# A change to a kernel

A Trainium2 kernel in raw Bass. Each change is traced through the code before it is run; then its result is given, and at the end why.

## The inputs

From the reference program:

~~~python
kernel_name = 'mk_prb_d1_jaxref_r4_b799e8'
~~~

The reference program's inputs, by name, type and shape:

~~~text
L0_attn_x: float32 [16, 1024, 256]
L0_attn_Wq: float32 [256, 256]
L0_attn_bq: float32 [256]
L0_attn_Wk: float32 [256, 256]
L0_attn_bk: float32 [256]
L0_attn_Wv: float32 [256, 256]
L0_attn_bv: float32 [256]
L0_attn_Wo: float32 [256, 256]
L0_attn_bo: float32 [256]
L0_attn_token_positions: int32 [512]
L0_ffn_W_fc: float32 [1024, 256]
L0_ffn_W_proj: float32 [256, 1024]
~~~

## The kernel

This version passes the check below. Parts that the changes do not touch are left out, as marked.

~~~python
from contextlib import ExitStack
import numpy as np
import concourse.bass as bass
from concourse import mybir
F32, F32R, BF16, I32 = mybir.dt.float32, mybir.dt.float32r, mybir.dt.bfloat16, mybir.dt.int32
ALU, ACT, AX = mybir.AluOpType, mybir.ActivationFunctionType, mybir.AxisListType
P = 128
B, S, D = 16, 1024, 256
H, DK, F = 16, 16, 1024
NF = DK // 2
THETA, LN_EPS, SCALE = 10000.0, 1e-5, 1.0 / DK ** 0.5
BETA, THRESHOLD, STEPS = 0.9, 1.0, 5
NT = S // P
G = 512
NG = S // G
KD = D // P
NFT = F // P
NTILE = H // 2
NQUAD = H // 4
VW = DK + 1
BOUND_HALF = 131 / 256
GAP_LIMIT = 64.0 / SCALE
MASKED = -1e30
UNITS = [(0, 0), (3, 0), (2, 0), (1, 0), (0, 1), (7, 1), (6, 1), (5, 1), (4, 1), (1, 1), (2, 1), (3, 1)]
assert sorted(UNITS) == [(kt, g) for kt in range(NT) for g in range(NG) if (g + 1) * G > kt * P]
NU = len(UNITS)
NUNIT = NQUAD * NU
GROUP_END = [n for n in range(NU) if n + 1 == NU or UNITS[n + 1][1] != UNITS[n][1]]
DIAG = [kt // (G // P) == g for kt, g in UNITS]
ND = sum(DIAG)
LAG = 2
NPB = 3
NSLOT = 2
def first_query(kt, g):
    return max(kt * P, g * G)
def width(n):
    kt, g = UNITS[n % NU]
    return (g + 1) * G - first_query(kt, g)
def diag_before(n):
    return n // NU * ND + sum(DIAG[:n % NU])
NFC = NG * NFT
FRONT = 5
MLP_END = NUNIT - 4
def mlp_halves():
    items = [item for i in range(FRONT, NFC) for item in ((0, i), (1, i - 1))] + [(1, NFC - 1)]
    halves = [(c, i, half) for c, i in items for half in range(2)]
    share = [width(n) + P if n < MLP_END else 0 for n in range(NUNIT + LAG)]
    total, done, steps, taken = sum(share), 0, [], 0
    for n in range(NUNIT + LAG):
        done += share[n]
        upto = len(halves) * done // total
        steps.append(halves[taken:upto])
        taken = upto
    return steps
def spike_thresholds():
    f = np.float32
    def count(y):
        mem, spikes = f(0), 0
        for _ in range(STEPS):
            reset = f(mem - f(THRESHOLD) > 0)
            mem = f(f(f(BETA) * mem + y) - reset * f(THRESHOLD))
            spikes += bool(mem - f(THRESHOLD) > 0)
        return spikes
    edges = []
    for n in range(1, STEPS + 1):
        lo, hi = f(0), f(2)
        while np.nextafter(lo, hi) < hi:
            mid = f((lo + hi) / f(2))
            mid = mid if lo < mid < hi else np.nextafter(lo, hi)
            lo, hi = (lo, mid) if count(mid) >= n else (mid, hi)
        edges.append(float(lo))
    return edges
def layer_kernel(nc, x, wqk, bqk, wv, bv, wfc, wproj, wo, bo, tables, consts, out):
    edges = spike_thresholds()
    with ExitStack() as ctx:
        KB = 1024
        def here():
            return (nc.sbuf_base + 31) // 32 * 32
        arena_at = here()
        ctx.enter_context(nc.sbuf_tensor("arena", [P, 32 * KB // 4], F32))
        def shared(name, shape, dt, at):
            return nc.alloc_sbuf_tensor_at(name, shape, dt, offset=arena_at + at)
        def sb(name, shape, dt=F32):
            return ctx.enter_context(nc.sbuf_tensor(name, shape, dt))
# ... lines 85 to 88 left out
        xn_at = here()
        xn = sb("xn", [P, NT, D])
        squares = nc.alloc_sbuf_tensor_at("squares", [P, 4, 2, G], BF16, offset=xn_at)
        h_sq_at = here()
        h_sq = sb("h_sq", [P, G])
        h_hi, h_lo = ([sb(f"{n}{i}", [P, G], F32R) for i in range(2)] for n in ("h_hi", "h_lo"))
        count = sb("count", [P, G], BF16)
        q_stack = sb("q_stack", [P, NTILE, S], F32R)
# ... lines 97 to 108 left out
        attn = sb("attn", [P, KD, S])
        numer_at = here()
        numer = sb("numer", [P, S])
        shift = nc.alloc_sbuf_tensor_at("shift", [H, S], F32R, offset=numer_at)
        own_qk = nc.alloc_sbuf_tensor_at("own_qk", [P, NG, 2, G], BF16, offset=numer_at)
        denom = sb("denom", [64, P])
        recip_at = here()
# ... lines 116 to 119 left out
            nc.alloc_sbuf_tensor_at(n, shape, F32, offset=at) for n, shape, at in (
                ("wqk_in", [P, KD, 4 * P], recip_at), ("wv_in", [P, KD, D], h_sq_at),
                ("wfc_in", [P, KD, F], resid_at), ("wproj_in", [P, NFT, D], attn_at)))
        const = sb("const", [P, 2 * P + 3 * H])
        ident, causal = const[:, 0:P], const[:, P:2 * P]
        sel = sb("sel", [P, 3, H], BF16)
        bqk_sb, neg_bqk = sb("bqk_sb", [P, 4]), sb("neg_bqk", [P, 4])
        bv_sb, bo_sb = sb("bv_sb", [P, D]), sb("bo_sb", [P, D])
        stats = sb("stats", [P, NT, 6])
        mean, var, mean_gap, rstd = (sb(n, [P, NT]) for n in ("mean", "var", "mean_gap", "rstd"))
        ln_a, ln_b, neg_half = (sb(n, [P, NT]) for n in ("ln_a", "ln_b", "neg_half"))
        k_max, q_gap, gap, gap_all = (sb(n, [H, 1]) for n in ("k_max", "q_gap", "gap", "gap_all"))
        flag = sb("flag", [1, 1], I32)
        row_max = sb("row_max", [P, NT, H])
        recip_dram = nc.dram_tensor("recip_dram", [KD, H // KD, S], F32, kind="Internal").ap()
        pair = [ctx.enter_context(nc.psum_tensor(f"pair{i}", [P, 2, G], F32)) for i in range(4)]
        pv_bank, fc_bank, proj_bank = pair[2][:, 0, :], pair[2][:, 1, :], pair[3]
        xT_bank = (pair[2][:, 1, :], pair[0][:, 0, :], pair[0][:, 1, :], pair[2][:, 1, :])
        QK_PAIR = (1, 3, 0, 1)
        v_bank = (pair[3][:, 0, :], pair[2][:, 1, :], pair[2][:, 0, :], pair[3][:, 1, :])
        def sem(name):
            return ctx.enter_context(nc.semaphore(name))
        w_in = [sem(f"w_in_{n}") for n in ("qk", "v", "fc", "proj")]
        w_hi, w_lo = sem("w_hi"), sem("w_lo")
        consts_in, table_in, bias_in, wo_in = sem("consts_in"), sem("table_in"), sem("bias_in"), sem("wo_in")
        cleared, consts_done = sem("cleared"), sem("consts_done")
        x_in, resid_in = sem("x_in"), sem("resid_in")
# ... lines 147 to 153 left out
        v_ps, v_copied, v_done = sem("v_ps"), sem("v_copied"), sem("v_done")
        wo_ps, out_done = sem("wo_ps"), sem("out_done")
        out_sent = [sem("out_sent0"), sem("out_sent1")]
        own_done = [sem("own_done0"), sem("own_done1")]
        norm_ps, norm_used, gap_done, gap_max, flag_done = (
            sem(n) for n in ("norm_ps", "norm_used", "gap_done", "gap_max", "flag_done"))
        max_ps, max_done, max_step = sem("max_ps"), sem("max_done"), sem("max_step")
        shift_done, shift_in = sem("shift_done"), sem("shift_in")
        fc_ps, relu_done, sq_h, h_hi_done, h_lo_done, proj_done = (
# ... lines 163 to 170 left out
        NMAX = H * NT
        STACK_DMAS = 3 * 2
        HALVES = mlp_halves()
        STEPS_ALL = range(NUNIT + LAG)
        CONTRACTED = {i: n for n in STEPS_ALL for c, i, half in HALVES[n] if c and half}
        XT_AT = {NUNIT - 1: 0, NUNIT: 1}
        Y_AT = {CONTRACTED[g * NFT + NFT - 1]: g for g in range(NG)}
        SPIKES_AT = {CONTRACTED[g * NFT + NFT - 1] + 2 * a + part: (g, a, range(3 * part, 3 * part + 3))
                     for g in range(NG) for a in range(2) for part in range(2)}
        assert max(SPIKES_AT) < NUNIT + LAG
        GROUP_ENDS = {q * NU + n + LAG: (q, g) for q in range(NQUAD) for g, n in enumerate(GROUP_END)}
        STATS_AT, ROOT_AT, XN_AT, BO_AT = 4, 14, 18, 3
        INVERT_AT, DIVIDE_AT = 2 * NU + LAG + 3, 2 * NU + LAG + 9
        stood = sem("stood")
        def alone(eng, s, value):
            eng.wait_ge(s, value)
            eng.sem_inc(stood, 1)
        block = ctx.enter_context(nc.Block())
        @block.sync
        def _(sp):
            sp.dma_start(xn[:, :, :], x[0].rearrange("(t p) d -> p t d", p=P)).then_inc(x_in, 16)
            sp.dma_start(const[:, :], consts).then_inc(consts_in, 16)
            sp.dma_start(bqk_sb[:, :], bqk).then_inc(consts_in, 16)
            for n, (dst, src) in enumerate(((wqk_in, wqk), (wv_in, wv), (wfc_in, wfc), (wproj_in, wproj))):
                sp.dma_start(dst[:, :, :], src.rearrange("(k p) n -> p k n", p=P)).then_inc(w_in[n], 16)
                if n == 0:
                    sp.dma_start(table[:, :, :], tables.rearrange("t p s -> p t s")).then_inc(table_in, 16)
            sp.dma_start(bv_sb[:, :], bv.partition_broadcast(P)).then_inc(bias_in, 16)
            sp.dma_start(bo_sb[:, :], bo.partition_broadcast(P)).then_inc(bias_in, 16)
            sp.dma_start(wo_sb[:, :, :], wo.rearrange("(k p) n -> p k n", p=P)).then_inc(wo_in, 16)
            def load_x(b, last):
                alone(sp, norm_ps, last + 1)
                sp.dma_start(xn[:, :, :], x[b].rearrange("(t p) d -> p t d", p=P)).then_inc(x_in, 16)
            def load_resid(b):
                sp.dma_start(resid[:, :, :], x[b].rearrange("(t p) d -> p t d", p=P)).then_inc(resid_in, 16)
# ... lines 206 to 223 left out
            def stored(b):
                for s in out_sent:
                    alone(sp, s, (b + 1) * 2 * 16)
            def load_shift(b):
                for n in range(2):
                    if n == 0:
                        sp.wait_ge(norm_used, b * 3 + 3)
                    else:
                        alone(sp, shift_in, b * 2 * 16 + 16)
                        sp.wait_ge(shift_done, b + 1)
                    sp.dma_start(q_stack[6:P:64, :, :].bitcast(F32), shift[:, :].bitcast(F32)).then_inc(shift_in, 16)
            def gather(b):
                for quad in range(NQUAD):
                    k, base = quad // 2, quad % 2 * 64
                    sp.wait_ge(numer_done, (b * NQUAD + quad) * 2 + 2)
                    sp.dma_start(denom[base // 2:base // 2 + 32, :], numer[DK:P:32, :]).then_inc(denom_in, 16)
                    for i in range(4):
                        sp.dma_start(attn[base + DK * i:base + DK * (i + 1), k, :],
                                     numer[32 * i:32 * i + DK, :]).then_inc(numer_in[k], 16)
                    if quad % 2:
                        sp.wait_ge(recip_done, b * KD + k + 1)
                        sp.dma_start(recip_dram[k].rearrange("h (c q) -> (h c) q", q=P), denom[:, :]
                                     ).then_inc(recip_out, 16)
                        alone(sp, recip_out, (b * KD + k + 1) * 16)
                        sp.dma_start(recip_rows[:, :],
                                     recip_dram[k].unsqueeze(1).broadcast_to([H // KD, DK, S])
                                     ).then_inc(recip_in, 16)
# ... lines 251 to 267 left out
        def _(pool):
            def chained(ins):
                ins.then_inc(ln_step, 1)
# ... lines 271 to 274 left out
            LN_OPS = 5
# ... lines 276 to 289 left out
            def add_bo(b, t):
                if t == 0:
                    pool.wait_ge(resid_in, b * 16 + 16)
                pool.tensor_tensor(resid[:, t, :], resid[:, t, :], bo_sb[:, :], ALU.add).then_inc(xb_done, 1)
# ... lines 294 to 300 left out
            def rotary(b, last):
                for u in range(4):
# ... lines 303 to 305 left out
                    if u == 1:
# ... lines 307 to 310 left out
                        q, k = (planes[i][:, 0, :, :].bitcast(F32) for i in range(2))
                        pool.tensor_tensor(own_qk[:, 0, :, :], q, k, ALU.mult).then_inc(own_done[0], 1)
            def widest_gap(b):
                alone(pool, gap_done, b + 1)
                pool.partition_all_reduce(gap_all[:, :], gap[:, :], H, bass.bass_isa.ReduceOp.max
                                          ).then_inc(gap_max, 1)
            def h_low(b, i):
                if i >= 2:
                    pool.wait_ge(proj_done, b * NFC + i - 1)
                pool.wait_ge(h_hi_done, b * NFC + i + 1)
                pool.tensor_tensor(h_lo[i % 2][:, :], h_sq[:, :], h_hi[i % 2][:, :].bitcast(F32),
                                   ALU.subtract).then_inc(h_lo_done, 1)
            def mask(b, n):
                alone(pool, exp_done, (b * NUNIT + n) * 2 + 2)
# ... lines 325 to 327 left out
            def projection(b, last):
                rotary(b, last)
                add_bv(b, range(4))
                h_low(b, 0)
                widest_gap(b)
                add_bv(b, range(4, NT))
                for i in range(1, FRONT):
                    h_low(b, i)
            def attention(b, more):
                for n in STEPS_ALL:
                    if n < NUNIT and DIAG[n % NU]:
                        mask(b, n)
                    for c, i, half in HALVES[n]:
                        if not c and half:
                            h_low(b, i)
                    if BO_AT <= n < BO_AT + NT:
                        add_bo(b, n - BO_AT)
                    if n == ROOT_AT and more:
                        root(b + 1)
# ... lines 347 to 355 left out
            def high_xT(b, n):
                g, k = n // 2, n % 2
                act.wait_ge(xT_ps, b * 4 + n + 1)
                act.activation(xT_hi[:, k, g * G:(g + 1) * G], xT_bank[n], ACT.Copy).then_inc(xT_hi_done, 1)
# ... lines 360 to 366 left out
            def take_v(b, n):
                act.wait_ge(v_ps, b * 4 + n + 1)
                act.activation(v_sb[:, 2 * n:2 * n + 2, :, 0:DK], v_bank[n].rearrange(
                    "p (t h d) -> p t h d", t=2, d=DK), ACT.Copy).then_inc(v_copied, 1)
# ... lines 371 to 375 left out
            def projection(b):
                high_xT(b, 2)
                high_xT(b, 3)
                high_qk(b, 0)
                high_qk(b, 1)
                for n in range(4):
                    take_v(b, n)
                high_qk(b, 2)
                rectify(b, 0)
                high_qk(b, 3)
                for i in range(1, FRONT):
                    rectify(b, i)
            def attention(b, more):
                for n in STEPS_ALL:
                    if n < NUNIT:
                        w = width(n)
                        if n >= NPB:
                            act.wait_ge(pv_done, b * NUNIT + n - NPB + 1)
                        for pr in range(2):
                            m = 2 * n + pr
                            act.wait_ge(scores_ps, b * 2 * NUNIT + m + 1)
                            act.activation(probs[n % NPB][:, 2 * pr:2 * pr + 2, 0:w], pair[m % NSLOT][:, :, 0:w],
                                           ACT.Exp, scale=SCALE).then_inc(exp_done, 1)
                    for c, i, half in HALVES[n]:
                        if not c and half:
                            rectify(b, i)
                    if more and n in XT_AT:
                        high_xT(b + 1, XT_AT[n])
# ... lines 404 to 415 left out
        def _(dve):
# ... lines 417 to 419 left out
            def low_weight(n):
                hi, lo, whole = weights[n]
                dve.wait_ge(w_hi, n + 1)
                dve.tensor_tensor(lo[:, :, :], whole[:, :, :], hi[:, :, :].bitcast(F32), ALU.subtract).then_inc(w_lo, 1)
            def small_constants():
                dve.wait_ge(consts_in, 16 * 2)
                dve.tensor_copy(sel[:, :, :].rearrange("p a h -> p (a h)"), const[:, 2 * P:2 * P + 3 * H]
                                ).then_inc(consts_done, 1)
                dve.tensor_scalar(neg_bqk[:, :], bqk_sb[:, :], -1.0, None, ALU.mult).then_inc(consts_done, 1)
            def statistics(b, t):
                if t == 0:
                    dve.wait_ge(x_in, b * 16 + 16)
                dve.bn_stats(stats[:, t, :], xn[:, t, :]).then_inc(stats_done, 1)
            def variance(b):
                base = b * 6
                dve.wait_ge(stats_done, b * NT + NT)
                dve.tensor_tensor(mean_gap[:, :], stats[:, :, 1], stats[:, :, 4], ALU.subtract).then_inc(vec_step, 1)
                dve.tensor_tensor(mean[:, :], stats[:, :, 1], stats[:, :, 4], ALU.add).then_inc(vec_step, 1)
# ... lines 438 to 445 left out
            def normalise(b, t):
                dve.wait_ge(rstd_done, b + 1)
                dve.tensor_scalar(xn[:, t, :], xn[:, t, :], mean[:, t:t + 1], rstd[:, t:t + 1],
                                  ALU.subtract, ALU.mult).then_inc(xn_done, 1)
# ... lines 450 to 471 left out
            def own_product(b):
                dve.wait_ge(plane_hi, b * 4 + 4)
                q, k = (planes[i][:, 0, :, :].bitcast(F32) for i in range(2))
                dve.tensor_tensor(own_qk[:, 1, :, :], q, k, ALU.mult).then_inc(own_done[1], 1)
            def low_qk(b, u):
                dve.wait_ge(plane_hi, b * 4 + u + 1)
                dve.tensor_tensor(planes[u % 2][:, 1, :, :], rot[u % 2][:, :, :],
                                  planes[u % 2][:, 0, :, :].bitcast(F32), ALU.subtract).then_inc(plane_lo, 1)
            def invert(b, k):
                dve.wait_ge(denom_in, (b * NQUAD + 2 * k + 2) * 16)
                dve.reciprocal(denom[:, :], denom[:, :]).then_inc(recip_done, 1)
            def divide(b, k):
                dve.wait_ge(numer_in[k], (b + 1) * 2 * 4 * 16)
                dve.wait_ge(recip_in, (b * KD + k + 1) * 16)
                dve.tensor_tensor(attn[:, k, :], attn[:, k, :], recip_rows[:, :], ALU.mult).then_inc(attn_done, 1)
            def finish(b, banks):
                for n in banks:
                    if n >= 2:
                        dve.wait_ge(out_sent[n % 2], (b * 2 + 1) * 16)
                    dve.wait_ge(wo_ps, b * 4 + n + 1)
                    dve.tensor_tensor(out_sb[n % 2][:, :, :], pair[n // 2][:, n % 2, :].rearrange(
                        "p (t d) -> p t d", d=D), resid[:, 2 * n:2 * n + 2, :], ALU.add).then_inc(out_done, 1)
            def bound(b):
                dve.wait_ge(norm_ps, b + 1)
                dve.tensor_reduce(k_max[:, :], pair[3][64:64 + H, :, :], AX.XY, ALU.max).then_inc(norm_used, 1)
                dve.tensor_reduce(q_gap[:, :], pair[3][32:32 + H, :, :], AX.XY, ALU.max).then_inc(norm_used, 1)
                dve.wait_ge(norm_used, b * 3 + 2)
                dve.scalar_tensor_tensor(gap[:, :], k_max[:, :], BOUND_HALF, q_gap[:, :], ALU.mult, ALU.add
                                         ).then_inc(gap_done, 1)
                dve.tensor_scalar(shift[0:H, :].rearrange("h (g q) -> h g q", q=G), pair[3][0:H, :, :],
                                  k_max[:, 0:1], -BOUND_HALF, ALU.add, ALU.mult).then_inc(norm_used, 1)
            def raise_flag(b):
                dve.wait_ge(gap_max, b + 1)
                dve.tensor_scalar(flag[:, :], gap_all[0:1, :], GAP_LIMIT, None, ALU.is_gt).then_inc(flag_done, 1)
            def exact_shift(b):
                flat = pair[1][:, :, :].rearrange("p a q -> p (a q)")
                for m in range(NMAX):
                    h, qt = m // NT, m % NT
                    col = (h % 2) * 8 + h // 2
                    dve.wait_ge(max_ps, b * (NMAX + 1) + m + 1)
                    dve.tensor_tensor(flat[:, qt * P:(qt + 1) * P], flat[:, qt * P:(qt + 1) * P], causal, ALU.add
                                      ).then_inc(max_step, 1)
                    dve.wait_ge(max_step, b * NMAX + m + 1)
                    dve.tensor_reduce(row_max[:, qt, col:col + 1], flat[:, 0:(qt + 1) * P], AX.X, ALU.max
                                      ).then_inc(max_done, 1)
                dve.wait_ge(max_ps, b * (NMAX + 1) + NMAX + 1)
                heads = pair[0][0:H, :, :].rearrange("p a q -> p (a q)")
                dve.tensor_tensor(shift[:, :], shift[:, :].bitcast(F32), heads, ALU.subtract).then_inc(shift_done, 1)
            def settle_shift(b):
                dve.wait_ge(flag_done, b + 1)
                dve.memset(row_max[:, :, :], 0.0)
                loose = dve.value_load(flag[0:1, 0:1], min_val=0, max_val=1)
                with dve.If(loose > 0):
                    exact_shift(b)
                with dve.Else():
                    dve.sem_inc(max_done, NMAX)
                    dve.sem_inc(max_step, NMAX)
                    dve.sem_inc(shift_done, 1)
            def activate_h(b, i):
                dve.wait_ge(relu_done, b * NFC + i + 1)
                dve.tensor_tensor(h_sq[:, :], h_sq[:, :], h_sq[:, :], ALU.mult).then_inc(sq_h, 1)
                if i >= 2:
                    dve.wait_ge(proj_done, b * NFC + i - 1)
                dve.wait_ge(sq_h, b * NFC + i + 1)
                dve.tensor_copy(h_hi[i % 2][:, :], h_sq[:, :]).then_inc(h_hi_done, 1)
# ... lines 537 to 568 left out
            def projection(b, last):
                low_xT(b, 2)
                rotate(b, 0)
                low_xT(b, 3)
                if last is not None:
                    invert(last, 1)
                rotate(b, 1)
                low_qk(b, 0)
                rotate(b, 2)
                low_qk(b, 1)
                if last is not None:
                    divide(last, 1)
                else:
                    low_weight(2)
                rotate(b, 3)
                low_qk(b, 2)
                if last is None:
                    low_weight(3)
                activate_h(b, 0)
                own_product(b)
                low_qk(b, 3)
                if last is not None:
                    finish(last, range(2))
                activate_h(b, 1)
                bound(b)
                if last is not None:
                    finish(last, range(2, 4))
                raise_flag(b)
                settle_shift(b)
                for i in range(2, FRONT):
                    activate_h(b, i)
            def attention(b, more):
                for n in STEPS_ALL:
                    if n in GROUP_ENDS:
                        take_numer(b, *GROUP_ENDS[n])
                    if n in Y_AT:
                        take_y(b, Y_AT[n])
                    if n in SPIKES_AT:
                        spikes(b, *SPIKES_AT[n])
                    if n == INVERT_AT:
                        invert(b, 0)
                    if n == DIVIDE_AT:
                        divide(b, 0)
                    if more:
                        if STATS_AT <= n < STATS_AT + NT:
                            statistics(b + 1, n - STATS_AT)
                        if n == STATS_AT + NT:
                            variance(b + 1)
                        if XN_AT <= n < XN_AT + NT:
                            normalise(b + 1, n - XN_AT)
                        if n in XT_AT:
                            low_xT(b + 1, XT_AT[n])
                    for c, i, half in HALVES[n]:
                        if not c and half:
                            activate_h(b, i)
# ... lines 624 to 644 left out
        def _(pe):
            def split_product(bank, parts):
                for n, (lhsT, rhs) in enumerate(parts):
                    ins = pe.matmul(bank, lhsT, rhs, start=n == 0, stop=n == len(parts) - 1)
                return ins
            def transpose(b, n, last):
                g, k = n // 2, n % 2
                pe.wait_ge(xn_done, b * NT + 4 * g + 4)
                if n == 3:
                    pe.wait_ge(xT_lo_done, b * 4 + 1)
                if n == 0 and last is not None:
                    pe.wait_ge(relu_done, last * NFC + NFC)
                if n == 1 and last is not None:
                    pe.wait_ge(exp_done, (last + 1) * NUNIT * 2 - 1)
                for t in range(4):
                    ins = pe.transpose(xT_bank[n][:, t * P:(t + 1) * P], xn[:, 4 * g + t, k * P:(k + 1) * P], ident)
                ins.then_inc(xT_ps, 1)
# ... lines 662 to 697 left out
            def output(b, next_b, tiles):
                pe.wait_ge(attn_done, b * KD + KD)
                for t in tiles:
                    n = t // 2
                    if next_b is not None and t == 0:
                        pe.wait_ge(rot_done, next_b * 4 + 3)
                    if next_b is not None and t == 4:
                        pe.wait_ge(rot_done, next_b * 4 + 4)
                    ins = split_product(pair[n // 2][:, n % 2, (t % 2) * D:(t % 2 + 1) * D],
                                        [(attn[:, k, t * P:(t + 1) * P], wo_sb[:, k, :]) for k in range(KD)])
                    if t % 2:
                        ins.then_inc(wo_ps, 1)
            def norms(b):
                pe.wait_ge(v_copied, b * 4 + 4)
                pe.wait_ge(sq_done, b * 4 + 4)
                for s in own_done:
                    pe.wait_ge(s, b + 1)
                for g in range(NG):
                    q2, k2, own = (lambda eo: squares[:, 2 * g, eo, :], lambda eo: squares[:, 2 * g + 1, eo, :],
                                   lambda eo: own_qk[:, g, eo, :])
                    both = range(2)
                    split_product(pair[3][0:H, g, :], [(sel[:, 0, :], q2(eo)) for eo in both])
                    split_product(pair[3][64:64 + H, g, :], [(sel[:, 0, :], k2(eo)) for eo in both])
                    ins = split_product(pair[3][32:32 + H, g, :], [(sel[:, 1, :], q2(eo)) for eo in both]
                                        + [(sel[:, 2, :], own(eo)) for eo in both])
                ins.then_inc(norm_ps, 1)
            def row_maxima(b, last):
                flat = pair[1][:, :, :].rearrange("p a q -> p (a q)")
                for m in range(NMAX):
                    h, qt = m // NT, m % NT
                    rows = slice(64 * (h % 2), 64 * (h % 2) + 64)
                    if m == 0:
                        pe.wait_ge(shift_in, b * 2 * 16 + 16)
                        if last is not None:
                            pe.wait_ge(out_done, last * 4 + 4)
                        for s in stacked:
                            pe.wait_ge(s, (b + 1) * 2 * STACK_DMAS * 16)
                    else:
                        pe.wait_ge(max_done, b * NMAX + m)
                    for g in range(qt * P // G + 1):
                        w = min(G, (qt + 1) * P - g * G)
                        ins = pe.matmul(flat[:, g * G:g * G + w], q_stack[rows, h // 2, qt * P:(qt + 1) * P],
                                        k_stack[rows, h // 2, g * G:g * G + w], start=True, stop=True)
                    ins.then_inc(max_ps, 1)
                pe.wait_ge(max_done, (b + 1) * NMAX)
                for qt in range(NT):
                    ins = pe.transpose(pair[0][0:H, qt // 4, (qt % 4) * P:(qt % 4 + 1) * P], row_max[:, qt, :], ident)
                ins.then_inc(max_ps, 1)
            def expand(b, i, half):
                g, f = i // NFT, i % NFT
                cols, m = slice(g * G, (g + 1) * G), slice(f * P, (f + 1) * P)
                if half == 0:
                    if i == 0:
                        pe.wait_ge(v_copied, b * 4 + 2)
                    else:
                        pe.wait_ge(relu_done, b * NFC + i)
                k = half
                for n, (w, xT) in enumerate(((wfc_hi, xT_hi), (wfc_lo, xT_hi), (wfc_hi, xT_lo))):
                    ins = pe.matmul(fc_bank, w[:, k, m], xT[:, k, cols], start=half == 0 and n == 0,
                                    stop=half == 1 and n == 2)
                if half:
                    ins.then_inc(fc_ps, 1)
            def contract(b, i, half):
                g, f = i // NFT, i % NFT
                if half == 0:
                    if i == 0:
                        pe.wait_ge(norm_used, b * 3 + 3)
                    pe.wait_ge(h_lo_done, b * NFC + i + 1)
                if f == 0 and g:
                    pe.wait_ge(y_copied, b * 4 + half + 1)
# ... lines 768 to 776 left out
            def whole(step, b, i):
                for half in range(2):
                    step(b, i, half)
            def projection(b, last):
                if last is None:
                    pe.wait_ge(w_lo, 1)
                queries_keys(b, last)
                if last is None:
                    pe.wait_ge(w_lo, 2)
                values(b, last)
                if last is None:
                    pe.wait_ge(w_lo, 3)
                    pe.wait_ge(consts_done, 2)
                whole(expand, b, 0)
                if last is not None:
                    output(last, b, range(4))
                whole(expand, b, 1)
                if last is not None:
                    output(last, b, range(4, 6))
                norms(b)
                if last is not None:
                    output(last, b, range(6, NT))
                if last is None:
                    pe.wait_ge(w_lo, 4)
                whole(expand, b, 2)
                whole(contract, b, 0)
                alone(pe, flag_done, b + 1)
                loose = pe.value_load(flag[0:1, 0:1], min_val=0, max_val=1)
                with pe.If(loose > 0):
                    row_maxima(b, last)
                with pe.Else():
                    pe.sem_inc(max_ps, NMAX + 1)
                for i in range(2, FRONT):
                    whole(contract, b, i - 1)
                    if i + 1 < FRONT:
                        whole(expand, b, i + 1)
            def scores(b, n, last):
                quad, (kt, g) = n // NU, UNITS[n % NU]
                q0 = first_query(kt, g)
                for pr in range(2):
                    m = 2 * n + pr
                    if m >= NSLOT:
                        pe.wait_ge(exp_done, b * 2 * NUNIT + m - NSLOT + 1)
                    elif last is not None:
                        pe.wait_ge(out_done, last * 4 + 2 * m + 2)
                    for half in range(2):
                        rows = slice(64 * half, 64 * half + 64)
                        tile = 2 * quad + pr
                        ins = pe.matmul(pair[m % NSLOT][:, half, 0:width(n)],
                                        k_stack[rows, tile, kt * P:(kt + 1) * P], q_stack[rows, tile, q0:(g + 1) * G],
                                        start=True, stop=True)
                    ins.then_inc(scores_ps, 1)
            def weigh(b, n):
                quad, (kt, g) = n // NU, UNITS[n % NU]
                q0 = first_query(kt, g)
                first, end = kt == 0, n % NU in GROUP_END
                pe.wait_ge(exp_done, b * 2 * NUNIT + 2 * n + 2)
                if DIAG[n % NU]:
                    pe.wait_ge(mask_done, b * NQUAD * ND + diag_before(n) + 1)
                if n == 0:
                    pe.wait_ge(v_done, b * NT + NT)
                elif first:
                    pe.wait_ge(numer_done, b * NQUAD * 2 + quad * 2 + g)
                for i in range(4):
                    ins = pe.matmul(pv_bank[32 * i:32 * i + VW, q0 - g * G:G], v_sb[:, kt, 4 * quad + i, :],
                                    probs[n % NPB][:, i, 0:width(n)], start=first, stop=end, skip_group_check=True)
                ins.then_inc(pv_done, 1)
            def attention(b, last, more):
                for s in stacked:
                    pe.wait_ge(s, (b + 1) * 2 * STACK_DMAS * 16)
                pe.wait_ge(shift_in, (b + 1) * 2 * 16)
                for n in STEPS_ALL:
                    if n < NUNIT:
                        scores(b, n, last)
                    for c, i, half in HALVES[n]:
                        (contract if c else expand)(b, i, half)
                    if more and n in XT_AT:
                        transpose(b + 1, XT_AT[n], b)
                    if n >= LAG:
                        weigh(b, n - LAG)
            pe.wait_ge(consts_in, 16 * 2)
            for n in range(2):
                transpose(0, n, None)
            projection(0, None)
# ... lines 861 to 866 left out
def rotary_tables():
    inv_freq = (np.float32(1.0) / np.float32(THETA) ** (np.arange(0, DK, 2, dtype=np.float32) / np.float32(DK))).astype(np.float32)
    angles = np.arange(S, dtype=np.float32)[None, :] * inv_freq[:, None]
    rows = np.tile(np.repeat(np.arange(NF), NTILE), 2)
    return np.stack([np.cos(angles), np.sin(angles)]).astype(np.float32)[:, rows, :]
def fixed_masks():
    i = np.arange(P)
    ident = (i[:, None] == i[None, :]).astype(np.float32)
    causal = np.where(i[None, :] <= i[:, None], 0.0, MASKED).astype(np.float32)
    head = i // 64 * NTILE + i % NTILE
    mine = (head[:, None] == np.arange(H)[None, :]).astype(np.float32)
    return np.concatenate([ident, causal, mine, np.float32(BOUND_HALF) * mine, -mine], axis=1)
def kernel(**inputs):
    import concourse.bacc as _bacc
    from concourse.bass_utils import run_bass_kernel_spmd as _run
    a = {n.split("_", 1)[1]: np.ascontiguousarray(inputs[n]) for n in inputs}
    half, freq, tile = (v.ravel() for v in np.meshgrid(np.arange(2), np.arange(NF), np.arange(NTILE), indexing="ij"))
    column = (2 * tile + half) * DK + 2 * freq
    order = [column, column + 1]
    laid = {
        "x": a["attn_x"],
        "wqk": np.concatenate([a[w][o].T for w in ("attn_Wq", "attn_Wk") for o in order], axis=1),
        "bqk": np.stack([a[v][o] for v in ("attn_bq", "attn_bk") for o in order], axis=1),
        "wv": a["attn_Wv"].T,
        "bv": a["attn_bv"],
        "wfc": a["ffn_W_fc"].T,
        "wproj": a["ffn_W_proj"].T,
        "wo": a["attn_Wo"].T,
        "bo": a["attn_bo"],
        "tables": rotary_tables(),
        "consts": fixed_masks(),
    }
    nc = _bacc.Bacc("TRN2", target_bir_lowering=False, num_devices=1, dynamic_dma_scratch_size=1024)
    arrays, args = {}, []
    for name, v in laid.items():
        v = np.ascontiguousarray(v)
        arrays[f"in_{name}"] = v
        args.append(nc.dram_tensor(f"in_{name}", v.shape, mybir.dt.from_np(v.dtype), kind="ExternalInput").ap())
    args.append(nc.dram_tensor("out", (B, S, D), F32, kind="ExternalOutput").ap())
    layer_kernel(nc, *args)
    r = _run(nc, [arrays], core_ids=[0])
    return r.results[0]["out"]
~~~

## The check

Each version is built for the chip and then run in the instruction-level simulator with its race detector on. The run must end, and the outputs must be finite and agree with the reference within bounds. A version can fail by a data race, a semaphore race, a deadlock, NaN or inf, wrong values, a read of memory that it has not written, or a refusal by the build. The simulator fills memory that was never written with NaN and refuses most reads of bytes that still belong to an earlier tile.

## Change 1, to the kernel above

~~~diff
--- before.py
+++ after.py
@@ -39,7 +39,7 @@
 def diag_before(n):
     return n // NU * ND + sum(DIAG[:n % NU])
 NFC = NG * NFT
-FRONT = 5
+FRONT = 4
 MLP_END = NUNIT - 4
 def mlp_halves():
     items = [item for i in range(FRONT, NFC) for item in ((0, i), (1, i - 1))] + [(1, NFC - 1)]
@@ -70,7 +70,7 @@
             lo, hi = (lo, mid) if count(mid) >= n else (mid, hi)
         edges.append(float(lo))
     return edges
-def layer_kernel(nc, x, wqk, bqk, wv, bv, wfc, wproj, wo, bo, tables, consts, out):
+def layer_kernel(nc, x, wqk, bqk, wv, bv, wfc, wproj, wo, bo, tables, consts, selectors, out):
     edges = spike_thresholds()
     with ExitStack() as ctx:
         KB = 1024
@@ -89,6 +89,7 @@
         xn_at = here()
         xn = sb("xn", [P, NT, D])
         squares = nc.alloc_sbuf_tensor_at("squares", [P, 4, 2, G], BF16, offset=xn_at)
+        row_max = nc.alloc_sbuf_tensor_at("row_max", [P, NT, NG * H], F32, offset=xn_at)
         h_sq_at = here()
         h_sq = sb("h_sq", [P, G])
         h_hi, h_lo = ([sb(f"{n}{i}", [P, G], F32R) for i in range(2)] for n in ("h_hi", "h_lo"))
@@ -109,7 +110,8 @@
         attn = sb("attn", [P, KD, S])
         numer_at = here()
         numer = sb("numer", [P, S])
-        shift = nc.alloc_sbuf_tensor_at("shift", [H, S], F32R, offset=numer_at)
+        shift = nc.alloc_sbuf_tensor_at("shift", [NG * H, G], F32R, offset=numer_at)
+        sel_in = nc.alloc_sbuf_tensor_at("sel_in", [P, 9 * H], F32, offset=numer_at)
         own_qk = nc.alloc_sbuf_tensor_at("own_qk", [P, NG, 2, G], BF16, offset=numer_at)
         denom = sb("denom", [64, P])
         recip_at = here()
@@ -120,20 +122,23 @@
             nc.alloc_sbuf_tensor_at(n, shape, F32, offset=at) for n, shape, at in (
                 ("wqk_in", [P, KD, 4 * P], recip_at), ("wv_in", [P, KD, D], h_sq_at),
                 ("wfc_in", [P, KD, F], resid_at), ("wproj_in", [P, NFT, D], attn_at)))
-        const = sb("const", [P, 2 * P + 3 * H])
+        const = sb("const", [P, 2 * P])
         ident, causal = const[:, 0:P], const[:, P:2 * P]
-        sel = sb("sel", [P, 3, H], BF16)
+        sel = sb("sel", [P, 9 * H], BF16)
+        by_one, by_half, by_minus = ([sel[:, (2 * i + 1 - g) * H:(2 * i + 3 - g) * H] for g in range(NG)] for i in range(3))
+        by_one_twice = sel[:, 7 * H:9 * H]
         bqk_sb, neg_bqk = sb("bqk_sb", [P, 4]), sb("neg_bqk", [P, 4])
         bv_sb, bo_sb = sb("bv_sb", [P, D]), sb("bo_sb", [P, D])
         stats = sb("stats", [P, NT, 6])
         mean, var, mean_gap, rstd = (sb(n, [P, NT]) for n in ("mean", "var", "mean_gap", "rstd"))
         ln_a, ln_b, neg_half = (sb(n, [P, NT]) for n in ("ln_a", "ln_b", "neg_half"))
-        k_max, q_gap, gap, gap_all = (sb(n, [H, 1]) for n in ("k_max", "q_gap", "gap", "gap_all"))
+        bound_max = sb("bound_max", [P, 1])
+        k_max, k_max1, q_gap, gap, gap_all = (sb(n, [NG * H, 1]) for n in ("k_max", "k_max1", "q_gap", "gap", "gap_all"))
         flag = sb("flag", [1, 1], I32)
-        row_max = sb("row_max", [P, NT, H])
         recip_dram = nc.dram_tensor("recip_dram", [KD, H // KD, S], F32, kind="Internal").ap()
         pair = [ctx.enter_context(nc.psum_tensor(f"pair{i}", [P, 2, G], F32)) for i in range(4)]
         pv_bank, fc_bank, proj_bank = pair[2][:, 0, :], pair[2][:, 1, :], pair[3]
+        norm_bank = pv_bank
         xT_bank = (pair[2][:, 1, :], pair[0][:, 0, :], pair[0][:, 1, :], pair[2][:, 1, :])
         QK_PAIR = (1, 3, 0, 1)
         v_bank = (pair[3][:, 0, :], pair[2][:, 1, :], pair[2][:, 0, :], pair[3][:, 1, :])
@@ -155,8 +160,8 @@
         wo_ps, out_done = sem("wo_ps"), sem("out_done")
         out_sent = [sem("out_sent0"), sem("out_sent1")]
         own_done = [sem("own_done0"), sem("own_done1")]
-        norm_ps, norm_used, gap_done, gap_max, flag_done = (
-            sem(n) for n in ("norm_ps", "norm_used", "gap_done", "gap_max", "flag_done"))
+        norm_ps, bound_step, norm_used, gap_done, gap_max, flag_done = (
+            sem(n) for n in ("norm_ps", "bound_step", "norm_used", "gap_done", "gap_max", "flag_done"))
         max_ps, max_done, max_step = sem("max_ps"), sem("max_done"), sem("max_step")
         shift_done, shift_in = sem("shift_done"), sem("shift_in")
         fc_ps, relu_done, sq_h, h_hi_done, h_lo_done, proj_done = (
@@ -191,6 +196,7 @@
             sp.dma_start(xn[:, :, :], x[0].rearrange("(t p) d -> p t d", p=P)).then_inc(x_in, 16)
             sp.dma_start(const[:, :], consts).then_inc(consts_in, 16)
             sp.dma_start(bqk_sb[:, :], bqk).then_inc(consts_in, 16)
+            sp.dma_start(sel_in[:, :], selectors).then_inc(consts_in, 16)
             for n, (dst, src) in enumerate(((wqk_in, wqk), (wv_in, wv), (wfc_in, wfc), (wproj_in, wproj))):
                 sp.dma_start(dst[:, :, :], src.rearrange("(k p) n -> p k n", p=P)).then_inc(w_in[n], 16)
                 if n == 0:
@@ -227,11 +233,13 @@
             def load_shift(b):
                 for n in range(2):
                     if n == 0:
-                        sp.wait_ge(norm_used, b * 3 + 3)
+                        sp.wait_ge(norm_used, b + 1)
                     else:
-                        alone(sp, shift_in, b * 2 * 16 + 16)
+                        alone(sp, shift_in, (b * 2 + 1) * NG * 16)
                         sp.wait_ge(shift_done, b + 1)
-                    sp.dma_start(q_stack[6:P:64, :, :].bitcast(F32), shift[:, :].bitcast(F32)).then_inc(shift_in, 16)
+                    for g in range(NG):
+                        sp.dma_start(q_stack[6:P:64, :, g * G:(g + 1) * G].bitcast(F32),
+                                     shift[g * H:(g + 1) * H, :].bitcast(F32)).then_inc(shift_in, 16)
             def gather(b):
                 for quad in range(NQUAD):
                     k, base = quad // 2, quad % 2 * 64
@@ -312,7 +320,7 @@
                         pool.tensor_tensor(own_qk[:, 0, :, :], q, k, ALU.mult).then_inc(own_done[0], 1)
             def widest_gap(b):
                 alone(pool, gap_done, b + 1)
-                pool.partition_all_reduce(gap_all[:, :], gap[:, :], H, bass.bass_isa.ReduceOp.max
+                pool.partition_all_reduce(gap_all[:, :], gap[:, :], NG * H, bass.bass_isa.ReduceOp.max
                                           ).then_inc(gap_max, 1)
             def h_low(b, i):
                 if i >= 2:
@@ -422,8 +430,8 @@
                 dve.wait_ge(w_hi, n + 1)
                 dve.tensor_tensor(lo[:, :, :], whole[:, :, :], hi[:, :, :].bitcast(F32), ALU.subtract).then_inc(w_lo, 1)
             def small_constants():
-                dve.wait_ge(consts_in, 16 * 2)
-                dve.tensor_copy(sel[:, :, :].rearrange("p a h -> p (a h)"), const[:, 2 * P:2 * P + 3 * H]
+                dve.wait_ge(consts_in, 16 * 3)
+                dve.tensor_copy(sel[:, :], sel_in[:, :]
                                 ).then_inc(consts_done, 1)
                 dve.tensor_scalar(neg_bqk[:, :], bqk_sb[:, :], -1.0, None, ALU.mult).then_inc(consts_done, 1)
             def statistics(b, t):
@@ -493,21 +501,25 @@
                         "p (t d) -> p t d", d=D), resid[:, 2 * n:2 * n + 2, :], ALU.add).then_inc(out_done, 1)
             def bound(b):
                 dve.wait_ge(norm_ps, b + 1)
-                dve.tensor_reduce(k_max[:, :], pair[3][64:64 + H, :, :], AX.XY, ALU.max).then_inc(norm_used, 1)
-                dve.tensor_reduce(q_gap[:, :], pair[3][32:32 + H, :, :], AX.XY, ALU.max).then_inc(norm_used, 1)
-                dve.wait_ge(norm_used, b * 3 + 2)
+                dve.tensor_reduce(bound_max[:, :], norm_bank, AX.X, ALU.max).then_inc(bound_step, 1)
+                dve.wait_ge(bound_step, b * 5 + 1)
+                for part, to in ((1, q_gap), (2, k_max), (3, k_max1)):
+                    dve.tensor_copy(to[:, :], bound_max[32 * part:32 * part + 32, :]).then_inc(bound_step, 1)
+                dve.wait_ge(bound_step, b * 5 + 4)
+                dve.tensor_tensor(k_max[:, :], k_max[:, :], k_max1[:, :], ALU.max).then_inc(bound_step, 1)
+                dve.wait_ge(bound_step, b * 5 + 5)
                 dve.scalar_tensor_tensor(gap[:, :], k_max[:, :], BOUND_HALF, q_gap[:, :], ALU.mult, ALU.add
                                          ).then_inc(gap_done, 1)
-                dve.tensor_scalar(shift[0:H, :].rearrange("h (g q) -> h g q", q=G), pair[3][0:H, :, :],
-                                  k_max[:, 0:1], -BOUND_HALF, ALU.add, ALU.mult).then_inc(norm_used, 1)
+                dve.tensor_scalar(shift[:, :], norm_bank[0:32, :], k_max[:, 0:1], -BOUND_HALF, ALU.add, ALU.mult
+                                  ).then_inc(norm_used, 1)
             def raise_flag(b):
                 dve.wait_ge(gap_max, b + 1)
                 dve.tensor_scalar(flag[:, :], gap_all[0:1, :], GAP_LIMIT, None, ALU.is_gt).then_inc(flag_done, 1)
             def exact_shift(b):
-                flat = pair[1][:, :, :].rearrange("p a q -> p (a q)")
+                flat = pair[0][:, :, :].rearrange("p a q -> p (a q)")
                 for m in range(NMAX):
                     h, qt = m // NT, m % NT
-                    col = (h % 2) * 8 + h // 2
+                    col = qt // (NT // NG) * H + (h % 2) * NTILE + h // 2
                     dve.wait_ge(max_ps, b * (NMAX + 1) + m + 1)
                     dve.tensor_tensor(flat[:, qt * P:(qt + 1) * P], flat[:, qt * P:(qt + 1) * P], causal, ALU.add
                                       ).then_inc(max_step, 1)
@@ -515,8 +527,8 @@
                     dve.tensor_reduce(row_max[:, qt, col:col + 1], flat[:, 0:(qt + 1) * P], AX.X, ALU.max
                                       ).then_inc(max_done, 1)
                 dve.wait_ge(max_ps, b * (NMAX + 1) + NMAX + 1)
-                heads = pair[0][0:H, :, :].rearrange("p a q -> p (a q)")
-                dve.tensor_tensor(shift[:, :], shift[:, :].bitcast(F32), heads, ALU.subtract).then_inc(shift_done, 1)
+                dve.tensor_tensor(shift[:, :], shift[:, :].bitcast(F32), pair[1][0:NG * H, 0, :], ALU.subtract
+                                  ).then_inc(shift_done, 1)
             def settle_shift(b):
                 dve.wait_ge(flag_done, b + 1)
                 dve.memset(row_max[:, :, :], 0.0)
@@ -592,9 +604,11 @@
                 activate_h(b, 1)
                 bound(b)
                 if last is not None:
-                    finish(last, range(2, 4))
+                    finish(last, [2])
                 raise_flag(b)
                 settle_shift(b)
+                if last is not None:
+                    finish(last, [3])
                 for i in range(2, FRONT):
                     activate_h(b, i)
             def attention(b, more):
@@ -708,28 +722,26 @@
                     if t % 2:
                         ins.then_inc(wo_ps, 1)
             def norms(b):
-                pe.wait_ge(v_copied, b * 4 + 4)
+                pe.wait_ge(v_copied, b * 4 + 3)
                 pe.wait_ge(sq_done, b * 4 + 4)
                 for s in own_done:
                     pe.wait_ge(s, b + 1)
-                for g in range(NG):
-                    q2, k2, own = (lambda eo: squares[:, 2 * g, eo, :], lambda eo: squares[:, 2 * g + 1, eo, :],
-                                   lambda eo: own_qk[:, g, eo, :])
-                    both = range(2)
-                    split_product(pair[3][0:H, g, :], [(sel[:, 0, :], q2(eo)) for eo in both])
-                    split_product(pair[3][64:64 + H, g, :], [(sel[:, 0, :], k2(eo)) for eo in both])
-                    ins = split_product(pair[3][32:32 + H, g, :], [(sel[:, 1, :], q2(eo)) for eo in both]
-                                        + [(sel[:, 2, :], own(eo)) for eo in both])
+                both = [(g, eo) for g in range(NG) for eo in range(2)]
+                split_product(norm_bank[0:32, :], [(by_one[g], squares[:, 2 * g, eo, :]) for g, eo in both])
+                split_product(norm_bank[32:64, :], [(by_half[g], squares[:, 2 * g, eo, :]) for g, eo in both]
+                              + [(by_minus[g], own_qk[:, g, eo, :]) for g, eo in both])
+                split_product(norm_bank[64:96, :], [(by_one_twice, squares[:, 1, eo, :]) for eo in range(2)])
+                ins = split_product(norm_bank[96:128, :], [(by_one[1], squares[:, 3, eo, :]) for eo in range(2)])
                 ins.then_inc(norm_ps, 1)
             def row_maxima(b, last):
-                flat = pair[1][:, :, :].rearrange("p a q -> p (a q)")
+                flat = pair[0][:, :, :].rearrange("p a q -> p (a q)")
                 for m in range(NMAX):
                     h, qt = m // NT, m % NT
                     rows = slice(64 * (h % 2), 64 * (h % 2) + 64)
                     if m == 0:
-                        pe.wait_ge(shift_in, b * 2 * 16 + 16)
+                        pe.wait_ge(shift_in, b * 2 * NG * 16 + NG * 16)
                         if last is not None:
-                            pe.wait_ge(out_done, last * 4 + 4)
+                            pe.wait_ge(out_done, last * 4 + 3)
                         for s in stacked:
                             pe.wait_ge(s, (b + 1) * 2 * STACK_DMAS * 16)
                     else:
@@ -740,8 +752,10 @@
                                         k_stack[rows, h // 2, g * G:g * G + w], start=True, stop=True)
                     ins.then_inc(max_ps, 1)
                 pe.wait_ge(max_done, (b + 1) * NMAX)
-                for qt in range(NT):
-                    ins = pe.transpose(pair[0][0:H, qt // 4, (qt % 4) * P:(qt % 4 + 1) * P], row_max[:, qt, :], ident)
+                for t in range(NT // NG):
+                    for g in range(NG):
+                        ins = pe.matmul(pair[1][0:NG * H, 0, t * P:(t + 1) * P], row_max[:, g * (NT // NG) + t, :], ident,
+                                        start=g == 0, stop=g == NG - 1)
                 ins.then_inc(max_ps, 1)
             def expand(b, i, half):
                 g, f = i // NFT, i % NFT
@@ -761,7 +775,7 @@
                 g, f = i // NFT, i % NFT
                 if half == 0:
                     if i == 0:
-                        pe.wait_ge(norm_used, b * 3 + 3)
+                        pe.wait_ge(v_copied, b * 4 + 4)
                     pe.wait_ge(h_lo_done, b * NFC + i + 1)
                 if f == 0 and g:
                     pe.wait_ge(y_copied, b * 4 + half + 1)
@@ -794,22 +808,22 @@
                 if last is not None:
                     output(last, b, range(4, 6))
                 norms(b)
+                if last is None:
+                    pe.wait_ge(w_lo, 4)
+                whole(contract, b, 0)
+                whole(expand, b, 2)
                 if last is not None:
                     output(last, b, range(6, NT))
-                if last is None:
-                    pe.wait_ge(w_lo, 4)
-                whole(expand, b, 2)
-                whole(contract, b, 0)
+                whole(contract, b, 1)
                 alone(pe, flag_done, b + 1)
                 loose = pe.value_load(flag[0:1, 0:1], min_val=0, max_val=1)
                 with pe.If(loose > 0):
                     row_maxima(b, last)
                 with pe.Else():
                     pe.sem_inc(max_ps, NMAX + 1)
-                for i in range(2, FRONT):
+                for i in range(3, FRONT):
+                    whole(expand, b, i)
                     whole(contract, b, i - 1)
-                    if i + 1 < FRONT:
-                        whole(expand, b, i + 1)
             def scores(b, n, last):
                 quad, (kt, g) = n // NU, UNITS[n % NU]
                 q0 = first_query(kt, g)
@@ -835,6 +849,7 @@
                     pe.wait_ge(mask_done, b * NQUAD * ND + diag_before(n) + 1)
                 if n == 0:
                     pe.wait_ge(v_done, b * NT + NT)
+                    pe.wait_ge(norm_used, b + 1)
                 elif first:
                     pe.wait_ge(numer_done, b * NQUAD * 2 + quad * 2 + g)
                 for i in range(4):
@@ -844,7 +859,7 @@
             def attention(b, last, more):
                 for s in stacked:
                     pe.wait_ge(s, (b + 1) * 2 * STACK_DMAS * 16)
-                pe.wait_ge(shift_in, (b + 1) * 2 * 16)
+                pe.wait_ge(shift_in, (b + 1) * 2 * NG * 16)
                 for n in STEPS_ALL:
                     if n < NUNIT:
                         scores(b, n, last)
@@ -854,7 +869,7 @@
                         transpose(b + 1, XT_AT[n], b)
                     if n >= LAG:
                         weigh(b, n - LAG)
-            pe.wait_ge(consts_in, 16 * 2)
+            pe.wait_ge(consts_in, 16 * 3)
             for n in range(2):
                 transpose(0, n, None)
             projection(0, None)
@@ -875,7 +890,9 @@
     causal = np.where(i[None, :] <= i[:, None], 0.0, MASKED).astype(np.float32)
     head = i // 64 * NTILE + i % NTILE
     mine = (head[:, None] == np.arange(H)[None, :]).astype(np.float32)
-    return np.concatenate([ident, causal, mine, np.float32(BOUND_HALF) * mine, -mine], axis=1)
+    zero = np.zeros_like(mine)
+    sel = [zero, mine, zero, np.float32(BOUND_HALF) * mine, zero, -mine, zero, mine, mine]
+    return np.concatenate([ident, causal], axis=1), np.concatenate(sel, axis=1)
 def kernel(**inputs):
     import concourse.bacc as _bacc
     from concourse.bass_utils import run_bass_kernel_spmd as _run
@@ -894,7 +911,8 @@
         "wo": a["attn_Wo"].T,
         "bo": a["attn_bo"],
         "tables": rotary_tables(),
-        "consts": fixed_masks(),
+        "consts": fixed_masks()[0],
+        "selectors": fixed_masks()[1],
     }
     nc = _bacc.Bacc("TRN2", target_bir_lowering=False, num_devices=1, dynamic_dma_scratch_size=1024)
     arrays, args = {}, []
~~~

### Trace

1. Hunks in order.
- `FRONT` 5→4; a `selectors` argument is added.
- `row_max` becomes [P, 8, 32] F32 at `xn_at`.
- `shift` becomes [32, 512], with `sel_in` [P, 144] beside it at `numer_at`. `const` shrinks and `sel` is flat with slices. `bound_max` and `k_max1` are new; `k_max`, `k_max1`, `q_gap`, `gap` and `gap_all` have 32 rows.
- `norm_bank = pv_bank`; semaphore `bound_step` is new.
- A third `consts_in` DMA; `load_shift` sends two DMAs per round; the all-reduce runs over 32 channels.
- `bound`, `exact_shift`, `norms` and `row_maxima` are rewritten, with `pair[0]` and `pair[1]` swapped.
- `finish(last, [3])` moves behind `settle_shift`. PE projection is reordered, `contract` waits on `v_copied`, and `weigh` also waits on `norm_used`. The host arrays are split.

2. Selectors. The host order is zero, mine, zero, half, zero, -mine, zero, mine, mine. `by_one[0]` is columns H:3H, mine then zero. `by_one[1]` is 0:2H, zero then mine. `by_half[0]` is 3H:5H and `by_minus[1]` is 4H:6H, zero then -mine. `by_one_twice` is 7H:9H. All are right and 32 wide.

3. Norm groups. Rows 0:32 hold q² for both groups; 32:64 hold half·q² minus own; 64:96 hold k² of group 0 twice; 96:128 hold zero, then k² of group 1. The max gives group 0 only its own keys and group 1 all keys, which is the causal bound. Do the four starts disturb each other? The Trainium skill states that a first matmul clears one bank by the 32-partition quadrants it writes. Each group has its own quadrant, so no.

4. Who holds bank `pair[2][:, 0]` before `norms`? It is `v_bank[2]`, read by `take_v(b, 2)`, which gives the third `v_copied`; `v_copied >= 4b+3` closes it. The next writer is `weigh` n=0, which waits `norm_used >= b+1`, set by the last reader.

5. `bound` for b=0: the reduce gives `bound_step` 1, three copies give 4, the max gives 5, each with a wait. For b=1 the base is 5, waits 6, 9, 10; for b=15 the base is 75 and the last wait is 80. The copies start at partitions 32, 64 and 96, quadrant starts, and land at 0. Operands of the max share quadrant 0. `norm_bank[0:32]` is a single PSUM input. All legal.

6. `load_shift`: round 0 raises `shift_in` by 32, and round 1 waits (2b+1)·32, so 32 for b=0 and 992 for b=15. The final wait is (b+1)·64. Each wait is the full sum of what can be in flight. Elements per DMA: 2·8·512 = 16·512. Partition steps stay in dim 0.

7. `sel_in` (576 bytes) shares bytes with `own_qk` and `shift`. Is it read before the pool product overwrites it? `small_constants` waits 48 and reads it. The pool product follows planes made from DVE rotations. The DVE opening and `rotate` are left out, so their order cannot be shown; `neg_bqk` in the same function makes an early place natural. `wproj_in` is 8192 bytes, exactly `attn`, so it does not reach `sel_in`. The other `consts_in` wait, PE's, is printed and also goes to `16 * 3`.

8. PE order. `contract(b, 0)` writes `proj_bank = pair[3]`. The value banks there are `v_bank[0]` and `[3]`, so `v_copied >= 4b+4` covers them, and norms no longer live there. `contract(b, 1)` before `flag_done` needs `h_low(b, 1)`, which sits behind `widest_gap`. That needs `gap_done`, from `bound`, from `norm_ps`, which PE issued earlier. No cycle. With FRONT=4 the tail runs i=3 only: expand 3, contract 2. Expands 0..3 and contracts 0..2 are done, matching `items` from (0,4), (1,3).

9. Rare branch. Scores go to `pair[0]` and the transposed maxima to `pair[1]` bank 0. `finish` 0, 1 and 2 are covered by `out_done >= 4·last+3`; tile 3 is in `pair[1]` bank 1. `scores` m=1 has a wait for `4·last+4`, emitted only where `last` is not None. The identity matmuls sum g=0 and g=1 rows where the other group's columns are zero, giving row g·16+head, column t·128+q, matching `shift`.

10. `row_max` on `xn`. It occupies the first 1024 bytes of `xn`'s 8192. Squares are finished with at `norm_ps`, so the memset does not harm them. Who else writes these bytes? `load_x(b, last)` waits only `alone(sp, norm_ps, last + 1)` and then writes all of `xn[:, :, :]`. The memset comes after `norm_ps`: bound, `gap_done`, pool reduction, `flag_done`, then `dve.memset(row_max[:, :, :], 0.0)`. In the loose branch writes and PE reads continue longer.

11. Could something earlier on the SP queue order it? The SP main sequence is left out. If `load_x` precedes `load_shift(b)`, only `norm_ps` guards it, and the DMA of x[b+1] overlaps the memset. The explicit `norm_ps` wait hints at this, since `norm_used` already implies it. If it follows `load_shift(b)`, the order comes through `shift_done`.

12. Does `shift_done` cover the memset? On the common path it is `dve.sem_inc(shift_done, 1)` with no increment attached to the memset. The Trainium skill's PSUM page warns that an increment by a sequencer-only instruction can fire while the prior engine instruction is in flight. So that order is weak too. For later batches, a wait through `stored(last)` would reach `finish(last, [3])`, issued after the memset; batch 0 has no such finish. The printed guard of `load_x` has not been moved to the new last user of `xn`.

13. Space shrinks: the separate 512-byte `row_max` and 192 bytes of `const` go, `sel` gains 192, and the small additions are below that. One more semaphore is harmless.

14. Weighing. Arithmetic, counts and banks close, and PE order closes on the common path. The open fault is `xn` overwritten by the next x load, guarded by `norm_ps`, against the later memset of the aliased `row_max`. It depends on the hidden SP order, though both placements leave a gap. A data race is the forecast, with a real chance that the hidden sequence orders it.

Verdict before the run: it fails with a data race (chance of passing: 42 in 100).

### Result

The version failed with a data race.

~~~text
RaceCondition: Single-core race (core 0)
WRITE(xn) without proper synchronization with prior op WRITE(row_max_59) which is DVE instruction #68, but this WRITE is only synchronized with DVE instructions through #67. The current op is SDMA packets on HWDGE queue of SP (qSPDynamicHW) engines 0,1,2,3,4,5,6,7,8,9,10,11,12,13,14,15 (#41 on engine 0).
Prior Instruction I-2135 : DVE Memset wait:S[flag_done]>=1 out=[dt.float32@row_max_59_set:[[256, 128], [1, 256]]] mode=Const constant=0 
Current Instruction I-141 :  SP DMACopy out=[dt.float32@xn_set:[[2048, 128], [256, 8], [1, 256]], R64[SP_bcreg0_lo:SP_bcreg0_hi]] in=[dt.float32@in_x_set:R[SP_tmp_139][[256, 128], [32768, 8], [1, 256]], R64[SP_bcreg0_lo:SP_bcreg0_hi]] queue=qSPDynamicHW mode=Copy oob_is_err=True cce_op=AluOpType.bypass single_packet=False ant_dge_precooked=True  update:S[x_in]+=16
~~~

## Trying a fix

Steps 10 and 12 found it: `load_x` writes `xn` (I-141) while the aliased `row_max` memset, I-2135, DVE #68, has no completion increment; ordering reaches only #67. The repair must signal that memset and make `load_x` wait, wherever it stands in the unseen SP order.

~~~diff
--- before.py
+++ after.py
@@ -165,4 +165,5 @@
         max_ps, max_done, max_step = sem("max_ps"), sem("max_done"), sem("max_step")
         shift_done, shift_in = sem("shift_done"), sem("shift_in")
+        row_clear = sem("row_clear")
         fc_ps, relu_done, sq_h, h_hi_done, h_lo_done, proj_done = (
             sem(n) for n in ("fc_ps", "relu_done", "sq_h", "h_hi_done", "h_lo_done", "proj_done"))
@@ -207,4 +208,5 @@
             def load_x(b, last):
                 alone(sp, norm_ps, last + 1)
+                alone(sp, row_clear, last + 1)
                 sp.dma_start(xn[:, :, :], x[b].rearrange("(t p) d -> p t d", p=P)).then_inc(x_in, 16)
             def load_resid(b):
@@ -532,5 +534,5 @@
             def settle_shift(b):
                 dve.wait_ge(flag_done, b + 1)
-                dve.memset(row_max[:, :, :], 0.0)
+                dve.memset(row_max[:, :, :], 0.0).then_inc(row_clear, 1)
                 loose = dve.value_load(flag[0:1, 0:1], min_val=0, max_val=1)
                 with dve.If(loose > 0):
~~~

One memset per batch makes `row_clear` reach `last + 1` exactly when the bytes of batch `last` are cleared. The memset needs only `flag_done`, which needs nothing behind `load_x`, so no cycle appears. Ordering through #67 suggests that `load_x` likely already stands behind `shift_done`, which covers the rare branch's reduces and matmuls. The cost is one semaphore. A hidden second fault, such as a left-out user of the `numer` bytes, is the remaining risk. Chance of passing: 83 in 100.

The patched version passed the check.

The run confirms that the order of the memset and `load_x` is now complete for the simulator; the patched version was not run on a chip. It cures the fault, giving up only the load's overlap with the memset. "Must signal that memset and make `load_x` wait" is too strong: a separate buffer, if there is room for one, would also do. "Wherever it stands" holds for the memset alone; the loose branch's later accesses rest on `shift_done` and a guess at the left-out SP order.

## Why change 1 failed

A DMA may overwrite a buffer only after the completion of every earlier compute access to the same bytes through its alias. The PSUM page of the Trainium skill states that a sequencer increment can fire while an earlier engine instruction is in flight, so a bare `sem_inc` reports no memset. Before the change `row_max` had its own buffer.

On a chip nothing orders the two writes either. Late zeros would corrupt `xn`; whether the memset could outlast the path is not run.

The trace in hindsight. The forecast was right. Steps 10 and 12 decided it and hold. Recounted: 1024 of 8192 bytes, `bound_step` waits 1, 4, 5 and 80 for the last batch, and `shift_in` waits 32 and 992.

Step 11's first placement, with only `norm_ps` as guard, rested on the left-out SP sequence; order through the instruction before the memset makes step 12's path the likely one. Step 12's remark on `stored(last)` for later batches rests on the same left-out lines. The patched version settles for the simulator the doubt of step 7 about `sel_in`, since those lines are unchanged.

To carry over. When a scratch tensor is moved onto a buffer that a DMA reloads, find, on each branch, the wait by which the DMA follows the completion of every earlier read and write of the scratch; a bare `sem_inc` after a memset does not report that the memset has completed.
